# A change to a kernel

A Trainium2 kernel in Tile for eight cores. Each change is traced through the code before it is run; then its result is given, and at the end why.

## The inputs

From the reference program:

~~~python
kernel_name = 'mk_vit_tower_cls_d1_tok_img1024_r4_2eb281'
~~~

The reference program's inputs, by name, type and shape, before any split over the cores:

~~~text
x: bfloat16 [16, 3, 256, 256]
cls_tok: bfloat16 [1, 1, 256]
L0_attn_in_proj_w: bfloat16 [768, 256]
L0_attn_in_proj_b: bfloat16 [768]
L0_attn_out_w: bfloat16 [256, 256]
L0_attn_out_b: bfloat16 [256]
L0_ffn_w1: bfloat16 [1024, 256]
L0_ffn_conv_w: bfloat16 [1024, 1, 3]
L0_ffn_conv_b: bfloat16 [1024]
L0_ffn_w2: bfloat16 [256, 1024]
~~~

## The kernel

This version passes the check below. Parts that the changes do not touch are left out, as marked.

~~~python
import math
from concourse import mybir
DT = mybir.dt
F32, F32R, F16, BF16, I16 = DT.float32, DT.float32r, DT.float16, DT.bfloat16, DT.int16
A = mybir.AluOpType
AF = mybir.ActivationFunctionType
# ... lines 7 to 14 stand in the diff
    nc = tc.nc
    V, S, G, T = nc.vector, nc.scalar, nc.gpsimd, nc.tensor
    out = outs[0]
    with (
        tc.sbuf_pool(name="const", bufs=1) as cp,
        tc.sbuf_pool(name="work", bufs=1) as wp,
        tc.psum_pool(name="psum", bufs=1) as pp,
    ):
        S.preload_act_table_set("natural_log_exp_and_others")
        xt = {}
        for im in range(2):
            for par in range(2):
                t = cp.tile([128, 3, 258], BF16, name=f"x{im}{par}")
                V.memset(t[:, :, 0:1], 0.0)
                V.memset(t[:, :, 257:258], 0.0)
                src = ins["x"][im].rearrange("c (p two) w -> two p c w", two=2)[par]
                (nc.sync if par == 0 else nc.scalar).dma_start(out=t[:, :, 1:257], in_=src)
                xt[im, par] = t
        def ctile(shape, dt, name):
            return cp.tile(shape, dt, name=name)
        jk = ctile([128, 128], F32, "jk")
        G.iota(jk[:], pattern=[[1, 128]], base=0, channel_multiplier=-1, allow_small_or_imprecise_dtypes=True)
        eqm, eq0, eqp = ctile([128, 128], F32, "eqm"), ctile([128, 128], F32, "eq0"), ctile([128, 128], F32, "eqp")
# ... lines 38 to 40 left out
        id16, idb = ctile([128, 128], F16, "id16"), ctile([128, 128], BF16, "idb")
        V.tensor_copy(id16[:], eq0[:])
        V.tensor_copy(idb[:], eq0[:])
        sw = {}
        for nm, base in (("su", eqp), ("s0", eq0), ("sd", eqm)):
            for wgt in {"su": (1, -1, 2), "s0": (1, -1, 2, -2), "sd": (1, -1, -2)}[nm]:
                t = ctile([128, 128], BF16, f"{nm}{wgt}".replace("-", "n"))
                V.tensor_scalar(t[:], base[:], float(wgt), None, A.mult)
                sw[nm, wgt] = t
        di, d16 = {}, {}
        for key, wgt in ((2048, 2048.0), (-1, -1.0), (1, 1.0), (-13, -(2.0 ** -13))):
            di[key] = ctile([128, 128], F32, f"di{key}".replace("-", "n"))
            V.tensor_scalar(di[key][:], eq0[:], wgt, None, A.mult)
        for wgt in (8192, -8192):
            d16[wgt] = ctile([128, 128], F16, f"dh{wgt}".replace("-", "n"))
            V.tensor_scalar(d16[wgt][:], eq0[:], float(wgt), None, A.mult)
        def cbias(val, name):
            t = ctile([128, 1], F32, name)
            V.memset(t[:], float(val))
            return t
        b_r11 = cbias(11 * LN2, "b_r11")
        b_yh = cbias(22 * LN2, "b_yh")
        b_half = cbias(-LN2, "b_half")
        b_eps = cbias(1e-5, "b_eps")
        b_m1536 = cbias(-1536.0, "b_m1536")
# ... lines 66 to 146 stand in the diff
            l, y, yh = sm("sq_l", n), sm("sq_y", n), sm("sq_yh", n)
            S.activation(out=l[:], in_=v, func=AF.Ln)
            S.activation(out=y[:], in_=l[:], func=AF.Exp, scale=-0.5)
            S.activation(out=yh[:], in_=l[:], func=AF.Exp, scale=-0.5, bias=b_half[:])
            s0 = sm("sq_s0", n, F32R)
            V.tensor_tensor(s0[:], v, y[:], A.mult)
            s0f = s0[:].bitcast(F32)
            d, c, s1, e, r1, r2 = (sm("sq_" + k, n) for k in ("d", "c", "s1", "e", "r1", "r2"))
            V.tensor_tensor(c[:], s0f, s0f, A.mult)
            V.tensor_tensor(d[:], v, c[:], A.subtract)
            V.tensor_tensor(c[:], d[:], yh[:], A.mult)
            V.tensor_tensor(s1[:], s0f, c[:], A.add)
            V.tensor_tensor(e[:], s1[:], s0f, A.subtract)
            V.scalar_tensor_tensor(r1[:], s0f, -2.0, e[:], A.mult, A.mult)
            V.tensor_tensor(r1[:], r1[:], d[:], A.add)
            V.tensor_tensor(r2[:], e[:], e[:], A.mult)
            V.tensor_tensor(r1[:], r1[:], r2[:], A.subtract)
            V.tensor_scalar(c[:], s1[:], 1.0 - 2.0 ** -24, None, A.mult)
            V.tensor_tensor(c[:], s1[:], c[:], A.subtract)
            V.tensor_tensor(d[:], s1[:], c[:], A.mult)
            V.tensor_tensor(e[:], r1[:], d[:], A.is_gt)
            V.scalar_tensor_tensor(d[:], d[:], -1.0, r1[:], A.mult, A.is_ge)
            V.tensor_tensor(e[:], e[:], d[:], A.subtract)
            V.tensor_tensor(e[:], e[:], c[:], A.mult)
            res = dst if dst is not None else sm("sq_res", n)[:]
# ... lines 172 to 178 stand in the diff
            return pair4(c, n)
        def pair4(c, n):
            e = wt("pr2", [128, n, 2])
            v = c[:].rearrange("p t (a two) -> p t a two", two=2)
            V.tensor_tensor(e[:].unsqueeze(3), v[:, :, :, 0:1], v[:, :, :, 1:2], A.add)
            r = wt("pr1", [128, n], bufs=4)
# ... lines 185 to 191 stand in the diff
            for j in range(2):
                V.tensor_tensor(c1[:, :, j, :], v[:, :, j, 0, :], v[:, :, j, 1, :], A.add)
            c2 = wt("s16c", [128, n, 4])
            V.tensor_tensor(c2[:], c1[:, :, 0, :], c1[:, :, 1, :], A.add)
            s = pair4(c2, n)
            mean = sm("ln_m", n)
            V.tensor_scalar(mean[:], s[:], 1.0 / 256.0, None, A.mult)
            d, dd = wt("ln_d", [128, n, 256], bufs=1), wt("ln_dd", [128, n, 256], bufs=1)
            for g in range(n):
                V.tensor_scalar(d[:, g, :], h[:, g, :], mean[:, g:g + 1], None, A.subtract)
            S.activation(out=dd[:], in_=d[:], func=AF.Square)
            vs = sum_b32(dd, n)
            ve = sm("ln_ve", n)
            V.tensor_scalar(ve[:], vs[:], 1.0 / 256.0, 1e-5, A.mult, A.add)
            s = sqrt_rn(ve[:], n)
            r, nsl = sm("ln_r", n), sm("ln_nsl", n)
            V.reciprocal(r[:], s[:])
            sh = sm("ln_sh", n, F32R)
            V.tensor_copy(sh[:], s[:])
# ... lines 211 to 219 stand in the diff
                V.tensor_tensor(ql[:], q0[:], qhf, A.subtract)
                V.scalar_tensor_tensor(rr[:], qhf, nsh[:, g:g + 1], d[:, g, :], A.mult, A.add)
                V.scalar_tensor_tensor(rr[:], qhf, nsl[:, g:g + 1], rr[:], A.mult, A.add)
                V.scalar_tensor_tensor(rr[:], ql[:], nsh[:, g:g + 1], rr[:], A.mult, A.add)
                V.scalar_tensor_tensor(rr[:], ql[:], nsl[:, g:g + 1], rr[:], A.mult, A.add)
                V.scalar_tensor_tensor(ln[:, g, :], rr[:], r[:, g:g + 1], q0[:], A.mult, A.add)
            return ln
        def energy(ln, dst, n=2):
            sq = wt("ln_dd", [128, n, 256], bufs=1)
            S.activation(out=sq[:], in_=ln[:], func=AF.Square)
            sqrt_rn(sum_b32(sq, n)[:], n, dst)
        def attention(h, ln):
# ... lines 232 to 259 stand in the diff
                for g in range(2):
                    T.matmul(p_[:, g * 128:(g + 1) * 128], l16[:, g, cs], id16[:], start=True, stop=True)
                T.matmul(p_[:, 256:257], l16c[0:1, cs], ones_h[0:1, 0:1], start=True, stop=True)
                S.activation(out=xT[:, ch, :], in_=p_[:, 0:257], func=AF.Copy)
                p_ = ps()
                T.matmul(p_[:, 0:NSEL], l16[:, 0, cs], P[:, 0, :], start=True, stop=False)
# ... lines 266 to 272 stand in the diff
                    T.matmul(p_[:, 0:257], wT[:, ch, 256 + hc * 128:256 + (hc + 1) * 128], xT[:, ch, :], start=ch == 0, stop=ch == 1)
                S.activation(out=kT[:, hc, :], in_=p_[:, 0:257], func=AF.Identity, bias=bq[:, 2 + hc:3 + hc])
# ... lines 275 to 284 stand in the diff
                for ch in range(2):
# ... lines 286 to 292 stand in the diff
                hc, hh = divmod(u, 2)
# ... lines 294 to 300 stand in the diff
            for g in range(3):
                n = 128 if g < 2 else 1
                p_ = ps()
# ... lines 304 to 321 stand in the diff
            T.matmul(p_[0:NSEL, 0:256], ones_b[:, 0:NSEL], ob[:], start=False, stop=True)
            S.activation(out=os_[0:NSEL, :], in_=p_[0:NSEL, 0:256], func=AF.Copy)
            pd = ps()
# ... lines 325 to 339 stand in the diff
                V.scalar_tensor_tensor(y[:, g, :], df[:], uns[:, g:g + 1], h[:, g, :] if g < 2 else cls_f[:], A.mult, A.add)
                V.tensor_tensor(y[:, g, :], y[:, g, :], p_[:, 0:256], A.add)
            return y
        def quant_scale(amax, n, tag):
            am, i_, sc, iv = (sm(tag + k, n) for k in ("am", "i", "sc", "iv"))
            V.tensor_scalar(am[:], amax, 1e-5, None, A.max)
            V.reciprocal(i_[:], am[:])
            V.tensor_scalar(sc[:], i_[:], 127.0, None, A.mult)
            V.tensor_scalar(iv[:], am[:], 1.0 / 127.0, None, A.mult)
            return sc, iv
        def ffn_in(y):
# ... lines 351 to 353 left out
                V.bn_aggr(mv[:, g, :], st[:, g, :])
            l, rstd = sm("f_l", 3), sm("f_rstd", 3)
            S.activation(out=l[:].unsqueeze(2), in_=mv[:, :, 1:2], func=AF.Ln, bias=b_eps[:])
            S.activation(out=rstd[:], in_=l[:], func=AF.Exp, scale=-0.5)
            z = wt("fz", [128, 3, 256], bufs=1)
            for g in range(3):
                V.tensor_scalar(z[:, g, :], y[:, g, :], mv[:, g, 0:1], rstd[:, g:g + 1], A.subtract, A.mult)
# ... lines 361 to 372 stand in the diff
                cs = slice(ch * 128, (ch + 1) * 128)
                p_ = ps()
                for g in range(2):
                    T.matmul(p_[:, g * 128:(g + 1) * 128], zq[:, g, cs], id16[:], start=True, stop=True)
                T.matmul(p_[:, 256:257], zq[0:1, 2, cs], ones_h[0:1, 0:1], start=True, stop=True)
                V.tensor_copy(xT2[:, ch, 2:258].rearrange("p (i g) -> p g i", g=2), p_[:, 0:256].rearrange("p (g i) -> p g i", g=2))
# ... lines 379 to 425 stand in the diff
            n = math.prod(shape[1:])
            v = arena[:, used[0]:used[0] + n]
            used[0] += n
            if dt != BF16:
                v = v.bitcast(dt)
            return v if len(shape) == 2 else v.rearrange("p (a b) -> p a b", b=shape[2])
        cls_b = cp.tile([128, 256], BF16, name="cls_b")
        nc.sync.dma_start(out=cls_b[:], in_=ins["cls_tok"][0, 0, :].partition_broadcast(128))
        wip = arena_view([128, 6, 256], BF16)
        nc.sync.dma_start(out=wip, in_=ins["L0_attn_in_proj_w"].rearrange("(t p) e -> p t e", p=128))
        wo = arena_view([128, 2, 256], BF16)
        nc.sync.dma_start(out=wo, in_=ins["L0_attn_out_w"].rearrange("(t p) e -> p t e", p=128))
        w1 = arena_view([128, 8, 256], BF16)
        nc.sync.dma_start(out=w1, in_=ins["L0_ffn_w1"].rearrange("(t p) e -> p t e", p=128))
        w2 = arena_view([128, 2, 1024], BF16)
        nc.sync.dma_start(out=w2, in_=ins["L0_ffn_w2"].rearrange("(t p) e -> p t e", p=128))
        bip = cp.tile([128, 6], BF16, name="bip")
        nc.sync.dma_start(out=bip[:], in_=ins["L0_attn_in_proj_b"].rearrange("(t p) -> p t", p=128))
        ob = cp.tile([1, 256], BF16, name="ob")
# ... lines 445 to 452 stand in the diff
        V.memset(ones_h[:], 1.0)
        ones_b = ctile([1, 128], BF16, "ones_b")
        V.memset(ones_b[:], 1.0)
        mean_w = ctile([128, 128], F16, "mean_w")
        V.memset(mean_w[:], 1.0)
        lt = ctile([128, 3, 257], F32, "lt")
        V.memset(lt[:], 0.0)
        V.tensor_scalar(lt[:, 0, 0:128], jk[:], 0.0, None, A.is_lt)
        V.tensor_scalar(lt[:, 0, 128:256], jk[:], 0.0, None, A.is_lt)
        V.tensor_scalar(lt[:, 1, 0:128], jk[:], 0.0, None, A.is_le)
        V.tensor_scalar(lt[:, 1, 128:256], jk[:], 0.0, None, A.is_lt)
        V.memset(lt[:, 0:2, 256:257], 1.0)
        iota27 = ctile([128, NSEL], F32, "iota27")
        G.iota(iota27[:], pattern=[[1, NSEL]], base=0, channel_multiplier=0, allow_small_or_imprecise_dtypes=True)
        pm = ctile([128, 8], F32, "pm")
        G.iota(pm[:], pattern=[[-16, 8]], base=0, channel_multiplier=1, allow_small_or_imprecise_dtypes=True)
        bm1, bmask = ctile([128, 8], F32, "bm1"), ctile([128, 8], F32, "bmask")
# ... lines 470 to 472 left out
        cls_f = ctile([128, 256], F32, "cls_f")
        V.tensor_copy(cls_f[:], cls_b[:])
        bq = ctile([128, 6], F32, "bq")
        V.tensor_copy(bq[:], bip[:])
        bq4 = ctile([128, 2], F32, "bq4")
# ... lines 478 to 481 left out
        for ch in range(2):
# ... lines 483 to 487 left out
        woT = ctile([128, 2, 256], F16, "woT")
        for ch in range(2):
            p_ = ps()
            for j in range(2):
                T.matmul(p_[:, j * 128:(j + 1) * 128], wo[:, j, ch * 128:(ch + 1) * 128], idb[:], start=True, stop=True)
            S.activation(out=woT[:, ch, :], in_=p_[:, 0:256], func=AF.Copy)
        def mean_abs(w_ap, name):
            acc = wp.tile([128, 4], F32, name="wq_acc", bufs=2)
            for j in range(4):
                sc = wp.tile([128, 512], F16, name="wq_scr", bufs=2)
                S.activation(out=sc[:], in_=w_ap[:, j * 512:(j + 1) * 512], func=AF.Abs, accum_out=acc[:, j:j + 1])
            p_ = ps()
            for j in range(4):
                T.matmul(p_[:, 0:1], ones_f[:], acc[:, j:j + 1], start=j == 0, stop=j == 3)
            mw = ctile([128, 1], F32, name)
            V.tensor_scalar(mw[:], p_[:, 0:1], 1.0 / 262144.0, 1e-5, A.mult, A.max)
# ... lines 504 to 514 stand in the diff
        ternary(w1q.rearrange("p t e -> p (t e)"), w1.rearrange("p t e -> p (t e)"), iw1)
        ternary(w2q.rearrange("p t e -> p (t e)"), w2.rearrange("p t e -> p (t e)"), iw2)
        w1k = ctile([128, 3, 2, 1024], F16, "w1k")
        for t in range(8):
            dg = wp.tile([128, 3, 128], F16, name="dg", bufs=2)
            V.tensor_tensor(dg[:], eq0[:].unsqueeze(1).broadcast_to([128, 3, 128]), cwf[:, t, :].unsqueeze(2).broadcast_to([128, 3, 128]), A.mult)
            for ch in range(2):
                p_ = ps()
                T.matmul(p_[:, 0:384], w1q[:, t, ch * 128:(ch + 1) * 128], dg[:].rearrange("p k c -> p (k c)"), start=True, stop=True)
                S.activation(out=w1k[:, :, ch, t * 128:(t + 1) * 128], in_=p_[:, 0:384].rearrange("p (k c) -> p k c", k=3), func=AF.Copy)
        w2T = ctile([128, 8, 256], F16, "w2T")
        for c in range(8):
            p_ = ps()
# ... lines 528 to 537 stand in the diff
        S.activation(out=l16c[:], in_=ln_c[:, 0, :], func=AF.Copy)
        def back(im, h):
# ... lines 540 to 556 stand in the diff
~~~

## The check

Each version is built for the chip and then run in the instruction-level simulator with its race detector on. The run must end, and the outputs must be finite and agree with the reference within bounds. A version can fail by a data race, a semaphore race, a deadlock, NaN or inf, wrong values, a read of memory that it has not written, or a refusal by the build. The simulator fills memory that was never written with NaN and refuses most reads of bytes that still belong to an earlier tile. Tile gives a tile its slot at its first write; tiles of one tag take their slots in the order in which the code first writes them, while other ready work may be reordered; a deadlock over slots is found when the kernel is built.

## Change 1, to the kernel above

~~~diff
--- before.py
+++ after.py
@@ -7,8 +7,10 @@
 AX = mybir.AxisListType
 LN2 = math.log(2.0)
 NSEL = 27
-W = 512
-HB = 3
+CW = 256
+HB = 5
+STEP = 3000
+PSB = {"xy": 2, "re": 3}
 def input_shard_spec():
     return {"x": (("core_a", "core_b", "hbm"), None, None, None)}
 def kernel(tc, ins, outs):
@@ -66,81 +68,175 @@
         def ps(name="big", shape=None, bufs=3):
             return pp.tile(shape or [128, 512], F32, name=name, tag=name, bufs=bufs)
         def wt(name, shape=None, dt=F32, bufs=1):
-            return wp.tile(shape or [128, W], dt, name=name, tag=name, bufs=bufs)
-        def hyp_chunk(im, c):
+            return wp.tile(shape or [128, CW], dt, name=name, tag=name, bufs=bufs)
+        def hyp_ops(im, c, half, hsum):
             xe, xo = xt[im, 0], xt[im, 1]
-            ix, iy = ps("ix", bufs=1), ps("iy", bufs=1)
             R, L, M = slice(2, 258), slice(0, 256), slice(1, 257)
-            for half in range(2):
-                o, o2 = ix[:, half * 256:(half + 1) * 256], iy[:, half * 256:(half + 1) * 256]
-                near, mid = (xo, xe) if half == 0 else (xe, xo)
-                up, dn = ("su", "s0") if half == 0 else ("s0", "sd")
-                taps = ((up, 1, near, R), ("s0", -2, mid, L), (dn, -1, near, L), ("s0", 2, mid, R), (up, -1, near, L), (dn, 1, near, R))
-                for n, (mt, wgt, src, sl) in enumerate(taps):
-                    T.matmul(o, sw[mt, wgt][:], src[:, c, sl], start=n == 0, stop=n == 5)
-                taps = ((dn, -1, L), (dn, -2, M), (up, 1, R), (up, 1, L), (up, 2, M), (dn, -1, R))
-                for n, (mt, wgt, sl) in enumerate(taps):
-                    T.matmul(o2, sw[mt, wgt][:], near[:, c, sl], start=n == 0, stop=n == 5)
-            hb = lambda name, dt=F32, n=HB: wt(name, dt=dt, bufs=n)
-            X, Y, a, al, M1, M2, M3 = (hb("h" + k) for k in ("X", "Y", "a", "al", "M1", "M2", "M3"))
-            ah, Q0, C1 = hb("hah", F32R), hb("hQ0", F16), hb("hC1", I16)
-            ahf = ah[:].bitcast(F32)
-            S.activation(out=X[:], in_=ix[:], func=AF.Abs)
-            S.activation(out=Y[:], in_=iy[:], func=AF.Abs)
-            V.scalar_tensor_tensor(a[:], X[:], 2.0 ** -60, Y[:], A.max, A.max)
-            V.tensor_tensor(X[:], X[:], Y[:], A.min)
-            b = X
-            S.activation(out=Y[:], in_=a[:], func=AF.Ln)
-            S.activation(out=Y[:], in_=Y[:], func=AF.Exp, scale=-1.0, bias=b_r11[:])
-            r11 = Y
-            S.activation(out=ah[:], in_=a[:], func=AF.Copy)
-            G.tensor_tensor(al[:], a[:], ahf, A.subtract)
-            V.tensor_tensor(Q0[:], b[:], r11[:], A.mult)
-            G.tensor_tensor(M1[:], Q0[:], ahf, A.mult)
-            G.tensor_tensor(M2[:], Q0[:], al[:], A.mult)
-            rho = ps("rho", bufs=2)
-            T.matmul(rho[:], di[2048][:], b[:], start=True, stop=False, skip_group_check=True)
-            T.matmul(rho[:], di[-1][:], M1[:], start=False, stop=False, skip_group_check=True)
-            T.matmul(rho[:], di[-1][:], M2[:], start=False, stop=True, skip_group_check=True)
-            V.scalar_tensor_tensor(C1[:], rho[:], 4.0, r11[:], A.mult, A.mult)
-            S.activation(out=M3[:], in_=C1[:], func=AF.Copy)
-            V.tensor_tensor(M1[:], C1[:], ahf, A.mult)
-            G.tensor_tensor(M2[:], C1[:], al[:], A.mult)
-            T.matmul(rho[:], di[-13][:], M1[:], start=False, stop=False, skip_group_check=True)
-            T.matmul(rho[:], di[-13][:], M2[:], start=False, stop=True, skip_group_check=True)
-            V.scalar_tensor_tensor(M1[:], rho[:], 4.0, r11[:], A.mult, A.mult)
-            Ep = ps("E", bufs=1)
-            T.matmul(Ep[:], d16[8192][:], Q0[:], start=True, stop=False)
-            T.matmul(Ep[:], di[1][:], M3[:], start=False, stop=False)
-            T.matmul(Ep[:], di[1][:], M1[:], start=False, stop=False)
-            T.matmul(Ep[:], d16[-8192][:], Q0[:], start=False, stop=True)
-            qq, C, B, t0 = X, Y, M2, al
-            S.activation(out=qq[:], in_=Q0[:], func=AF.Square, scale=2.0 ** -11)
-            S.activation(out=C[:], in_=Ep[:], func=AF.Square, scale=2.0 ** -24)
-            V.scalar_tensor_tensor(B[:], Ep[:], 2.0 ** -34, Q0[:], A.mult, A.mult)
-            V.scalar_tensor_tensor(t0[:], qq[:], 1.0, B[:], A.add, A.add)
-            V.scalar_tensor_tensor(X[:], t0[:], -1.0, qq[:], A.add, A.subtract)
-            G.tensor_tensor(X[:], B[:], X[:], A.subtract)
-            G.tensor_tensor(X[:], X[:], C[:], A.add)
-            V.tensor_tensor(al[:], t0[:], X[:], A.add)
-            t = al
-            S.activation(out=Y[:], in_=t[:], func=AF.Ln)
-            S.activation(out=ah[:], in_=Y[:], func=AF.Exp, scale=0.5)
-            S.activation(out=Y[:], in_=Y[:], func=AF.Exp, scale=-0.5, bias=b_yh[:])
-            s0f, yh, d, e2 = ahf, Y, X, C1
-            S.activation(out=M2[:], in_=s0f, func=AF.Square)
-            V.tensor_tensor(d[:], t[:], M2[:], A.subtract)
-            V.tensor_tensor(e2[:], d[:], yh[:], A.mult)
-            G.tensor_tensor(M1[:], e2[:], s0f, A.mult)
-            S.activation(out=M2[:], in_=e2[:], func=AF.Square, scale=2.0 ** -12)
-            V.scalar_tensor_tensor(M3[:], e2[:], 2.0 ** -23, s0f, A.mult, A.add)
-            V.scalar_tensor_tensor(M1[:], d[:], 2.0 ** 22, M1[:], A.mult, A.subtract)
-            G.tensor_tensor(M1[:], M1[:], M2[:], A.subtract)
-            V.scalar_tensor_tensor(M1[:], M1[:], 2.0 ** -45, yh[:], A.mult, A.mult)
-            V.tensor_tensor(M3[:], M3[:], M1[:], A.add)
-            p = wt("hp", bufs=4)
-            V.tensor_tensor(p[:], a[:], M3[:], A.mult)
-            return p
+            near, mid = (xo, xe) if half == 0 else (xe, xo)
+            up, dn = ("su", "s0") if half == 0 else ("s0", "sd")
+            tx = ((up, 1, near, R), ("s0", -2, mid, L), (dn, -1, near, L), ("s0", 2, mid, R), (up, -1, near, L), (dn, 1, near, R))
+            ty = ((dn, -1, near, L), (dn, -2, near, M), (up, 1, near, R), (up, 1, near, L), (up, 2, near, M), (dn, -1, near, R))
+            tiles, ops = {}, []
+            kinds = {"ah": F32R, "Q0": F16, "C1": I16}
+            def tl(nm):
+                if nm in ("ix", "iy"):
+                    k, j = "xy", nm == "iy"
+                elif nm in ("rho", "E"):
+                    k, j = "re", nm == "E"
+                else:
+                    k, j = nm, None
+                if k not in tiles:
+                    if j is not None:
+                        tiles[k] = ps(k, [128, 2, CW], bufs=PSB[k])
+                    elif k == "p":
+                        tiles[k] = wt("hp", bufs=4)
+                    else:
+                        tiles[k] = wt("h" + k, dt=kinds.get(k, F32), bufs=HB)
+                return tiles[k][:] if j is None else tiles[k][:, int(j), :]
+            def fp(nm):
+                return tl(nm).bitcast(F32) if nm == "ah" else tl(nm)
+            def add(eng, ns, o, ins, fn):
+                ops.append((eng, ns, o, ins, fn))
+            def conv(dst, taps):
+                def go():
+                    for n, (mt, wgt, src, sl) in enumerate(taps):
+                        T.matmul(tl(dst), sw[mt, wgt][:], src[:, c, sl], start=n == 0, stop=n == 5, skip_group_check=True)
+                add("T", 650, dst, (), go)
+            def mm(dst, wgt, src, start=False, stop=False, ns=430):
+                add("T", ns, dst, (src,) if start else (src, dst), lambda: T.matmul(tl(dst), wgt[:], fp(src), start=start, stop=stop, skip_group_check=True))
+            def act(o, i, func, **kw):
+                add("A", 310, o, (i,), lambda: S.activation(out=tl(o), in_=fp(i), func=func, **kw))
+            def tt(o, i, j, op):
+                add("D", 335, o, (i, j), lambda: V.tensor_tensor(tl(o), fp(i), fp(j), op))
+            def gt(o, i, j, op):
+                add("P", 620, o, (i, j), lambda: G.tensor_tensor(tl(o), fp(i), fp(j), op))
+            def stt(o, i, sc, j, op0, op1):
+                add("D", 345, o, (i, j), lambda: V.scalar_tensor_tensor(tl(o), fp(i), sc, fp(j), op0, op1))
+            conv("ix", tx)
+            conv("iy", ty)
+            act("X", "ix", AF.Abs)
+            act("Y", "iy", AF.Abs)
+            stt("a", "X", 2.0 ** -60, "Y", A.max, A.max)
+            tt("X", "X", "Y", A.min)
+            act("Y", "a", AF.Ln)
+            act("Y", "Y", AF.Exp, scale=-1.0, bias=b_r11[:])
+            act("ah", "a", AF.Copy)
+            gt("al", "a", "ah", A.subtract)
+            tt("Q0", "X", "Y", A.mult)
+            gt("M1", "Q0", "ah", A.mult)
+            gt("M2", "Q0", "al", A.mult)
+            mm("rho", di[2048], "X", start=True)
+            mm("rho", di[-1], "M1")
+            mm("rho", di[-1], "M2", stop=True)
+            stt("C1", "rho", 4.0, "Y", A.mult, A.mult)
+            act("M3", "C1", AF.Copy)
+            tt("M1", "C1", "ah", A.mult)
+            gt("M2", "C1", "al", A.mult)
+            mm("rho", di[-13], "M1")
+            mm("rho", di[-13], "M2", stop=True)
+            stt("M1", "rho", 4.0, "Y", A.mult, A.mult)
+            mm("E", d16[8192], "Q0", start=True, ns=107)
+            mm("E", di[1], "M3")
+            mm("E", di[1], "M1")
+            mm("E", d16[-8192], "Q0", stop=True, ns=107)
+            act("X", "Q0", AF.Square, scale=2.0 ** -11)
+            act("Y", "E", AF.Square, scale=2.0 ** -24)
+            stt("M2", "E", 2.0 ** -34, "Q0", A.mult, A.mult)
+            stt("al", "X", 1.0, "M2", A.add, A.add)
+            stt("X", "al", -1.0, "X", A.add, A.subtract)
+            gt("X", "M2", "X", A.subtract)
+            gt("X", "X", "Y", A.add)
+            tt("al", "al", "X", A.add)
+            act("Y", "al", AF.Ln)
+            act("ah", "Y", AF.Exp, scale=0.5)
+            act("Y", "Y", AF.Exp, scale=-0.5, bias=b_yh[:])
+            act("M2", "ah", AF.Square)
+            tt("X", "al", "M2", A.subtract)
+            tt("C1", "X", "Y", A.mult)
+            gt("M1", "C1", "ah", A.mult)
+            act("M2", "C1", AF.Square, scale=2.0 ** -12)
+            stt("M3", "C1", 2.0 ** -23, "ah", A.mult, A.add)
+            stt("M1", "X", 2.0 ** 22, "M1", A.mult, A.subtract)
+            gt("M1", "M1", "M2", A.subtract)
+            stt("M1", "M1", 2.0 ** -45, "Y", A.mult, A.mult)
+            tt("M3", "M3", "M1", A.add)
+            if c == 0:
+                add("D", 335, "sum", ("a", "M3"), lambda: hsum.begin(lambda o: V.tensor_tensor(o, tl("a"), tl("M3"), A.mult)))
+            else:
+                tt("p", "a", "M3", A.mult)
+                add("P", 620, "sum", ("p",), lambda: hsum.add(tl("p")))
+            return ops
+        class ChannelSum:
+            def __init__(self, dst):
+                self.dst, self.acc = dst, None
+            def begin(self, fn):
+                self.acc = wt("hsum", bufs=4)
+                fn(self.acc[:])
+            def add(self, p):
+                last = self.acc is self.dst
+                if not hasattr(self, "n"):
+                    self.n = 0
+                self.n += 1
+                o = self.acc[:] if self.n == 1 else self.dst
+                G.tensor_tensor(o, self.acc[:], p, A.add)
+        def run_chunks(chunks):
+            prog = []
+            ends, free_at = [], {"xy": [], "re": []}
+            for n, ops in enumerate(chunks):
+                wr, rd, base = {}, {}, len(prog)
+                last = {}
+                for e, ns, o, ins, fn in ops:
+                    me, deps = len(prog), set()
+                    for i in ins:
+                        if i in wr:
+                            deps.add(wr[i])
+                    deps.update(rd.get(o, ()))
+                    if o in wr:
+                        deps.add(wr[o])
+                    for k, names in (("xy", ("ix", "iy")), ("re", ("rho", "E"))):
+                        if o in names and k not in last and n >= PSB[k]:
+                            deps.update(free_at[k][n - PSB[k]])
+                        if o in names or set(ins) & set(names):
+                            last.setdefault(k, []).append(me)
+                    if me == base and n >= HB:
+                        deps.add(ends[n - HB])
+                    if o == "sum" and n % 3:
+                        deps.add(ends[n - 1])
+                    deps.discard(me)
+                    prog.append((e, ns, deps, fn, n))
+                    wr[o] = me
+                    rd[o] = []
+                    for i in ins:
+                        rd.setdefault(i, []).append(me)
+                ends.append(len(prog) - 1)
+                for k in free_at:
+                    free_at[k].append(last[k])
+            N = len(prog)
+            succ = [[] for _ in range(N)]
+            for i, (_, _, deps, _, _) in enumerate(prog):
+                for d in deps:
+                    succ[d].append(i)
+            tail = [0] * N
+            for i in reversed(range(N)):
+                same = [tail[j] + 150 for j in succ[i] if prog[j][4] == prog[i][4]]
+                tail[i] = prog[i][1] + max(same, default=0)
+            t = dict.fromkeys("DPAT", 0)
+            fin, left = [0] * N, [len(p[2]) for p in prog]
+            ready = {i: 0 for i in range(N) if not left[i]}
+            order = []
+            while ready:
+                i = min(ready, key=lambda i: (max(ready[i], t[prog[i][0]]), prog[i][4] * STEP - tail[i]))
+                e, ns, _, fn, _ = prog[i]
+                fin[i] = t[e] = max(ready.pop(i), t[e]) + ns
+                order.append(i)
+                for j in succ[i]:
+                    left[j] -= 1
+                    if not left[j]:
+                        ready[j] = max(fin[d] + (150 if prog[d][0] != prog[j][0] else 70) for d in prog[j][2])
+            engines = {mybir.EngineType.PE, mybir.EngineType.Activation, mybir.EngineType.DVE, mybir.EngineType.Pool}
+            with tc.manual_schedule(engines=engines):
+                for i in order:
+                    prog[i][3]()
         def sm(name, n, dt=F32):
             return wp.tile([128, n], dt, name=name, tag=name, bufs=2)
         def sqrt_rn(v, n, dst=None):
@@ -172,7 +268,7 @@
             V.tensor_tensor(res, s1[:], e[:], A.add)
             return res
         def sum_b32(z, n=2):
-            b = wt("b32", [128, n, 8])
+            b = wt("b32", [128, n, 8], bufs=2)
             V.tensor_reduce(b[:], z[:].rearrange("p t (b k) -> p t b k", k=32), AX.X, A.add)
             c = wt("b32c", [128, n, 4])
             V.tensor_tensor(c[:], b[:, :, 0:4], b[:, :, 4:8], A.add)
@@ -185,7 +281,7 @@
             V.tensor_tensor(r[:].unsqueeze(2), e[:, :, 0:1], e[:, :, 1:2], A.add)
             return r
         def layernorm_exact(h, n=2):
-            s16 = wt("s16", [128, n, 16])
+            s16 = wt("s16", [128, n, 16], bufs=2)
             V.tensor_reduce(s16[:], h[:].rearrange("p t (g l) -> p t l g", l=16), AX.X, A.add)
             c1 = wt("s16b", [128, n, 2, 4])
             v = s16[:].rearrange("p t (a two b) -> p t a two b", two=2, b=4)
@@ -211,9 +307,9 @@
             nsh = sm("ln_nsh", n)
             V.tensor_scalar(nsh[:], sh[:].bitcast(F32), -1.0, None, A.mult)
             V.scalar_tensor_tensor(nsl[:], s[:], -1.0, sh[:].bitcast(F32), A.mult, A.add)
-            ln = wt("ln", [128, n, 256])
+            ln = wt("ln", [128, n, 256], bufs=2)
             for g in range(n):
-                q0, qh, ql, rr = wt("dv_q0", [128, 256]), wt("dv_qh", [128, 256], F32R), wt("dv_ql", [128, 256]), wt("dv_r", [128, 256])
+                q0, qh, ql, rr = wt("dv_q0", [128, 256], bufs=2), wt("dv_qh", [128, 256], F32R, bufs=2), wt("dv_ql", [128, 256], bufs=2), wt("dv_r", [128, 256], bufs=2)
                 S.activation(out=q0[:], in_=d[:, g, :], func=AF.Copy, scale=r[:, g:g + 1])
                 S.activation(out=qh[:], in_=d[:, g, :], func=AF.Copy, scale=r[:, g:g + 1])
                 qhf = qh[:].bitcast(F32)
@@ -232,28 +328,28 @@
             en = sm("en", 3)
             energy(ln, en[:, 0:2])
             V.tensor_copy(en[:, 2:3], en_c[:])
-            erow = wt("erow", [128, 257])
+            erow = wt("erow", [128, 257], bufs=2)
             p_ = ps()
             for g in range(2):
-                dg = wt("edg", [128, 128])
+                dg = wt("edg", [128, 128], bufs=2)
                 V.tensor_scalar(dg[:], eq0[:], en[:, g:g + 1], None, A.mult)
                 T.matmul(p_[:, g * 128:(g + 1) * 128], ones_f[:], dg[:], start=True, stop=True)
             V.tensor_copy(erow[:, 0:256], p_[:, 0:256])
             V.tensor_copy(erow[:, 256:257], en[:, 2:3])
             gt, eq, rank = sm("rk_gt", 3), sm("rk_eq", 3), sm("rk", 3)
             for g in range(3):
-                scr = wt("rk_scr", [128, 257])
+                scr = wt("rk_scr", [128, 257], bufs=2)
                 V.tensor_scalar(scr[:], erow[:], en[:, g:g + 1], None, A.is_gt, A.add, accum_out=gt[:, g:g + 1])
                 V.scalar_tensor_tensor(scr[:], erow[:], en[:, g:g + 1], lt[:, g, :], A.is_equal, A.mult, accum_out=eq[:, g:g + 1])
             V.tensor_tensor(rank[:], gt[:], eq[:], A.add)
             uns = sm("uns", 3)
             V.tensor_scalar(uns[:], rank[:], float(NSEL) - 0.5, None, A.is_gt)
-            P = wt("P", [128, 3, NSEL], F16)
+            P = wt("P", [128, 3, NSEL], F16, bufs=2)
             for g in range(3):
                 V.tensor_scalar(P[:, g, :], iota27[:], rank[:, g:g + 1], None, A.is_equal)
-            l16 = wt("l16", [128, 2, 256], F16)
+            l16 = wt("l16", [128, 2, 256], F16, bufs=2)
             S.activation(out=l16[:], in_=ln[:], func=AF.Copy)
-            xT, xs = wt("xT", [128, 2, 257], F16), wt("xs", [128, 2, NSEL], F16)
+            xT, xs = wt("xT", [128, 2, 257], F16, bufs=2), wt("xs", [128, 2, NSEL], F16, bufs=2)
             for ch in range(2):
                 cs = slice(ch * 128, (ch + 1) * 128)
                 p_ = ps()
@@ -266,7 +362,7 @@
                 T.matmul(p_[:, 0:NSEL], l16[:, 1, cs], P[:, 1, :], start=False, stop=False)
                 T.matmul(p_[:, 0:NSEL], l16c[0:1, cs], P[0:1, 2, :], start=False, stop=True)
                 V.tensor_copy(xs[:, ch, :], p_[:, 0:NSEL])
-            kT, qbd = wt("kT", [128, 2, 257], F16), wt("qbd", [128, 2, 8, NSEL], F16)
+            kT, qbd = wt("kT", [128, 2, 257], F16, bufs=2), wt("qbd", [128, 2, 8, NSEL], F16, bufs=2)
             for hc in range(2):
                 p_ = ps()
                 for ch in range(2):
@@ -275,10 +371,10 @@
                 p_ = ps()
                 for ch in range(2):
                     T.matmul(p_[:, 0:NSEL], wT[:, ch, hc * 128:(hc + 1) * 128], xs[:, ch, :], start=ch == 0, stop=ch == 1)
-                qt = wt("qt", [128, NSEL])
+                qt = wt("qt", [128, NSEL], bufs=2)
                 S.activation(out=qt[:], in_=p_[:, 0:NSEL], func=AF.Identity, scale=0.25, bias=bq4[:, hc:hc + 1])
                 V.tensor_tensor(qbd[:, hc], qt[:].unsqueeze(1).broadcast_to([128, 8, NSEL]), bmask[:].unsqueeze(2).broadcast_to([128, 8, NSEL]), A.mult)
-            v16 = wt("v16", [128, 3, 256], F16)
+            v16 = wt("v16", [128, 3, 256], F16, bufs=2)
             for g in range(3):
                 n = 128 if g < 2 else 1
                 p_ = ps()
@@ -286,7 +382,7 @@
                     T.matmul(p_[0:n, 0:256], xT[:, ch, g * 128:g * 128 + n], wT[:, ch, 512:768], start=ch == 0, stop=ch == 1)
                 S.activation(out=v16[0:n, g, :], in_=p_[0:n, 0:256], func=AF.Copy)
             at = wt("at", [128, 3, 16 * NSEL], F16)
-            an = wt("an", [128, 4, 257], F16)
+            an = wt("an", [128, 4, 257], F16, bufs=2)
             R4 = 4 * NSEL
             for u in range(4):
                 p_ = ps()
@@ -294,7 +390,7 @@
                 T.matmul(p_[0:R4, 0:257], qbd[:, hc].rearrange("p h q -> p (h q)")[:, hh * R4:(hh + 1) * R4], kT[:, hc, :], start=True, stop=True)
                 nm, sm_, rs = sm("nm", 1), sm("smx", 1), sm("rs", 1)
                 V.tensor_reduce(nm[0:R4, :], p_[0:R4, 0:257], AX.X, A.max, negate=True)
-                ex = wt("ex", [128, 257])
+                ex = wt("ex", [128, 257], bufs=2)
                 S.activation(out=ex[0:R4, :], in_=p_[0:R4, 0:257], func=AF.Exp, bias=nm[0:R4, :], accum_out=sm_[0:R4, :])
                 V.reciprocal(rs[0:R4, :], sm_[0:R4, :])
                 V.tensor_scalar(an[0:R4, u, :], ex[0:R4, :], rs[0:R4, :], None, A.mult)
@@ -304,18 +400,18 @@
                 for u in range(4):
                     T.matmul(p_[0:n, u * R4:(u + 1) * R4], an[0:R4, u, g * 128:g * 128 + n], id16[0:R4, 0:R4], start=True, stop=True)
                 S.activation(out=at[0:n, g, :], in_=p_[0:n, 0:4 * R4], func=AF.Copy)
-            cT = wt("cT", [128, 2, NSEL], F16)
+            cT = wt("cT", [128, 2, NSEL], F16, bufs=2)
             for hc in range(2):
                 p_ = ps()
                 for g in range(3):
                     n = 128 if g < 2 else 1
                     T.matmul(p_[:, 0:8 * NSEL], v16[0:n, g, hc * 128:(hc + 1) * 128], at[0:n, g, hc * 8 * NSEL:(hc + 1) * 8 * NSEL], start=g == 0, stop=g == 2)
-                mk = wt("mk", [128, 8, NSEL])
+                mk = wt("mk", [128, 8, NSEL], bufs=2)
                 V.tensor_tensor(mk[:], p_[:, 0:8 * NSEL].rearrange("p (h q) -> p h q", h=8), bmask[:].unsqueeze(2).broadcast_to([128, 8, NSEL]), A.mult)
-                cr = wt("cr", [128, NSEL])
+                cr = wt("cr", [128, NSEL], bufs=2)
                 V.tensor_reduce(cr[:], mk[:].rearrange("p h q -> p q h"), AX.X, A.add)
                 V.tensor_scalar(cT[:, hc, :], cr[:], bq[:, 4 + hc:5 + hc], None, A.add)
-            os_ = wt("os", [128, 256], F16)
+            os_ = wt("os", [128, 256], F16, bufs=2)
             p_ = ps()
             for hc in range(2):
                 T.matmul(p_[0:NSEL, 0:256], cT[:, hc, :], woT[:, hc, :], start=hc == 0, stop=False)
@@ -325,15 +421,15 @@
             T.matmul(pd[:, 0:256], mean_w[:], l16[:, 0, :], start=True, stop=False)
             T.matmul(pd[:, 0:256], mean_w[:], l16[:, 1, :], start=False, stop=False)
             T.matmul(pd[:, 0:256], mean_w[0:1, :], l16c[0:1, :], start=False, stop=True)
-            df = wt("df", [128, 256])
+            df = wt("df", [128, 256], bufs=2)
             S.activation(out=df[:], in_=pd[:, 0:256], func=AF.Copy, scale=1.0 / 257.0)
-            PT = wt("PT", [128, 3, 128], F16)
+            PT = wt("PT", [128, 3, 128], F16, bufs=2)
             p_ = ps()
             for g in range(2):
                 T.matmul(p_[0:NSEL, g * 128:(g + 1) * 128], P[:, g, :], id16[:], start=True, stop=True)
             T.matmul(p_[0:NSEL, 256:384], P[0:1, 2, :], ones_h[0:1, :], start=True, stop=True)
             V.tensor_copy(PT[0:NSEL].rearrange("p g t -> p (g t)"), p_[0:NSEL, 0:384])
-            y = wt("y", [128, 3, 256])
+            y = wt("y", [128, 3, 256], bufs=2)
             for g in range(3):
                 p_ = ps()
                 T.matmul(p_[:, 0:256], PT[0:NSEL, g, :], os_[0:NSEL, :], start=True, stop=True)
@@ -361,12 +457,12 @@
             am = sm("f_am", 3)
             V.tensor_reduce(am[:], z[:], AX.X, A.max, apply_absolute_value=True)
             sc, iv = quant_scale(am[:], 3, "f1")
-            xT2 = wt("xT2", [128, 2, 260], F16)
+            xT2 = wt("xT2", [128, 2, 260], F16, bufs=2)
             V.memset(xT2[:, :, 0:1], 0.0)
             V.memset(xT2[:, :, 258:259], 0.0)
             zq = wt("zq", [128, 3, 256], F16)
             for g in range(3):
-                z1 = wt("z1", [128, 256], F16)
+                z1 = wt("z1", [128, 256], F16, bufs=2)
                 V.tensor_scalar(z1[:], z[:, g, :], sc[:, g:g + 1], 1536.0, A.mult, A.add)
                 V.tensor_scalar(zq[:, g, :], z1[:], -1536.0, iv[:, g:g + 1], A.add, A.mult)
             for ch in range(2):
@@ -379,47 +475,57 @@
                 V.tensor_copy(xT2[:, ch, 1:2], p_[:, 256:257])
             return xT2
         def ffn_out(im, y, xT2, mine):
+            gl = wt("gl", [128, 8, 257])
+            m = None
+            for c in range(8):
+                p_ = ps()
+                for ch in range(2):
+                    for k in range(3):
+                        T.matmul(p_[:, 0:257], w1k[:, k, ch, c * 128:(c + 1) * 128], xT2[:, ch, k:k + 257], start=ch == 0 and k == 0, stop=ch == 1 and k == 2)
+                S.activation(out=gl[:, c, :], in_=p_[:, 0:257], func=AF.Silu, scale=mw1[:], bias=cbT[:, c:c + 1])
+                ab = wt("gabs", [128, 257], bufs=2)
+                S.activation(out=ab[:], in_=gl[:, c, :], func=AF.Abs)
+                if m is not None:
+                    V.tensor_tensor(ab[:], ab[:], m[:], A.max)
+                m = ab
+            pt = ps()
+            for g in range(2):
+                T.matmul(pt[:, g * 128:(g + 1) * 128], m[:, 1 + g:257:2], eq0[:], start=True, stop=True)
+            T.matmul(pt[0:1, 256:384], m[:, 0:1], eq0[:], start=True, stop=True)
+            am = sm("f2_am", 3)
+            V.memset(am[:], 1.0)
+            V.tensor_reduce(am[:, 0:2], pt[:, 0:256].rearrange("p (g c) -> p g c", g=2), AX.X, A.max)
+            V.tensor_reduce(am[0:1, 2:3], pt[0:1, 256:384], AX.X, A.max)
+            sc, iv = quant_scale(am[:], 3, "f2")
+            pb = ps()
+            for g in range(2):
+                dgs = wt("dgs", [128, 128], bufs=2)
+                V.tensor_scalar(dgs[:], eq0[:], sc[:, g:g + 1], None, A.mult)
+                T.matmul(pb[:, 1 + g:257:2], ones_f[:], dgs[:], start=True, stop=True)
+            T.matmul(pb[:, 0:1], ones_f[0:1, :], sc[0:1, 2:3], start=True, stop=True)
+            V.tensor_scalar(iv[:], iv[:], mw2[:], None, A.mult)
+            gi, gq = wt("gi", [128, 8, 257], I16), wt("gq", [128, 8, 257], F16)
+            for q in range(4):
+                qs = slice(q * 2, q * 2 + 2)
+                V.tensor_tensor(gi[:, qs, :], gl[:, qs, :], pb[:, 0:257].unsqueeze(1).broadcast_to([128, 2, 257]), A.mult)
+                S.activation(out=gq[:, qs, :], in_=gi[:, qs, :], func=AF.Copy)
             for g in range(3):
                 n = 128 if g < 2 else 1
-                gl = wt("gl", [128, 1024])
-                for nh in range(2):
-                    p_ = ps()
-                    ns = slice(nh * 512, (nh + 1) * 512)
-                    for ch in range(2):
-                        for k in range(3):
-                            c0 = 2 + g + (k - 1) if g < 2 else k
-                            lhs = xT2[:, ch, c0:c0 + 255:2] if g < 2 else xT2[:, ch, c0:c0 + 1]
-                            T.matmul(p_[0:n, :], lhs, w1k[:, k, ch, ns], start=ch == 0 and k == 0, stop=False)
-                    T.matmul(p_[0:n, :], ones_h[0:1, 0:n], cbs[:, ns], start=False, stop=True)
-                    S.activation(out=gl[0:n, ns], in_=p_[0:n, :], func=AF.Silu, scale=mw1[0:n, :])
-                am = sm("f2_am", 1)
-                V.tensor_reduce(am[0:n, :], gl[0:n, :], AX.X, A.max, apply_absolute_value=True)
-                sc, iv = sm("f2_sc", 1), sm("f2_iv", 1)
-                V.tensor_scalar(am[0:n, :], am[0:n, :], 1e-5, None, A.max)
-                V.reciprocal(sc[0:n, :], am[0:n, :])
-                V.tensor_scalar(sc[0:n, :], sc[0:n, :], 127.0, None, A.mult)
-                V.tensor_scalar(iv[0:n, :], am[0:n, :], 1.0 / 127.0, mw2[0:n, :], A.mult, A.mult)
-                gq = wt("gq", [128, 1024], F16)
-                V.tensor_scalar(gq[0:n, :], gl[0:n, :], sc[0:n, :], 1536.0, A.mult, A.add)
-                gT = wt("gT", [128, 8, 128], F16)
-                for q in range(2):
-                    p_ = ps()
-                    for c in range(4):
-                        cc = q * 4 + c
-                        T.matmul(p_[:, c * 128:c * 128 + n], gq[0:n, cc * 128:(cc + 1) * 128], id16[0:n, 0:n], start=True, stop=True)
-                    S.activation(out=gT[:, q * 4:q * 4 + 4, 0:n], in_=p_[:].rearrange("p (c t) -> p c t", c=4)[:, :, 0:n], func=AF.Identity, bias=b_m1536[:])
                 p_ = ps()
                 for c in range(8):
-                    T.matmul(p_[0:n, 0:256], gT[:, c, 0:n], w2T[:, c, :], start=c == 0, stop=c == 7)
-                V.scalar_tensor_tensor(mine[0:n, im, g, :], p_[0:n, 0:256], iv[0:n, :], y[0:n, g, :], A.mult, A.add)
-        def front(im):
-            h = wt("h", [128, 2, 256], bufs=2)
-            pc = [hyp_chunk(im, c) for c in range(3)]
-            s01 = wt("s01")
-            G.tensor_tensor(s01[:], pc[0][:], pc[1][:], A.add)
-            G.tensor_tensor(h[:].rearrange("p g w -> p (g w)"), s01[:], pc[2][:], A.add)
-            return h
-        h0 = front(0)
+                    T.matmul(p_[0:n, 0:256], gq[:, c, 1 + g:257:2] if g < 2 else gq[:, c, 0:1], w2T[:, c, :], start=c == 0, stop=c == 7)
+                V.scalar_tensor_tensor(mine[0:n, g, :], p_[0:n, 0:256], iv[0:n, g:g + 1], y[0:n, g, :], A.mult, A.add)
+        def fronts(ims):
+            hs, chunks = [], []
+            for im in ims:
+                h = wt("h", [128, 2, 256], bufs=2)
+                hs.append(h)
+                for half in range(2):
+                    acc = ChannelSum(h[:, half, :])
+                    chunks += [hyp_ops(im, c, half, acc) for c in range(3)]
+            run_chunks(chunks)
+            return hs
+        h0, h1 = fronts((0, 1))
         arena = cp.tile([128, 8 * 1536], BF16, name="arena", tag="arena")
         used = [0]
         def arena_view(shape, dt):
@@ -445,8 +551,8 @@
         nc.sync.dma_start(out=ob[:], in_=ins["L0_attn_out_b"].rearrange("(o e) -> o e", o=1))
         cw = cp.tile([128, 8, 3], BF16, name="cw")
         nc.sync.dma_start(out=cw[:], in_=ins["L0_ffn_conv_w"].rearrange("(t p) o k -> p t (o k)", p=128))
-        cb = cp.tile([1, 1024], BF16, name="cb")
-        nc.sync.dma_start(out=cb[:], in_=ins["L0_ffn_conv_b"].rearrange("(o e) -> o e", o=1))
+        cb = cp.tile([128, 8], BF16, name="cb")
+        nc.sync.dma_start(out=cb[:], in_=ins["L0_ffn_conv_b"].rearrange("(t p) -> p t", p=128))
         ones_f = ctile([128, 128], F32, "ones_f")
         V.memset(ones_f[:], 1.0)
         ones_h = ctile([128, 128], F16, "ones_h")
@@ -504,11 +610,12 @@
             iw = ctile([128, 1], F32, name + "_i")
             V.reciprocal(iw[:], mw[:])
             return mw, iw
+        tern = arena_view([128, 2048], F16)
         def ternary(dst, src, iw):
-            t1 = wp.tile([128, 2048], F16, name="tern", tag="tern", bufs=1)
-            V.tensor_scalar(t1[:], src, iw[:], 1536.0, A.mult, A.add)
-            V.tensor_scalar(t1[:], t1[:], 1535.0, 1537.0, A.max, A.min)
-            V.tensor_scalar(dst, t1[:], -1536.0, None, A.add)
+            t1 = tern
+            V.tensor_scalar(t1, src, iw[:], 1536.0, A.mult, A.add)
+            V.tensor_scalar(t1, t1, 1535.0, 1537.0, A.max, A.min)
+            V.tensor_scalar(dst, t1, -1536.0, None, A.add)
         mw1, iw1 = mean_abs(w1.rearrange("p t e -> p (t e)"), "mw1")
         mw2, iw2 = mean_abs(w2.rearrange("p t e -> p (t e)"), "mw2")
         w1q, w2q = arena_view([128, 8, 256], F16), arena_view([128, 2, 1024], F16)
@@ -528,10 +635,11 @@
             for j in range(2):
                 T.matmul(p_[:, j * 128:(j + 1) * 128], w2q[:, j, c * 128:(c + 1) * 128], id16[:], start=True, stop=True)
             S.activation(out=w2T[:, c, :], in_=p_[:, 0:256], func=AF.Copy)
-        cbs = ctile([1, 1024], F16, "cbs")
-        V.tensor_scalar(cbs[:], cb[:], iw1[0:1, :], None, A.mult)
-        mine = ctile([128, 2, 3, 256], BF16, "mine")
-        V.memset(mine[:, :, 2, :], 0.0)
+        cbT = ctile([128, 8], F32, "cbT")
+        V.tensor_copy(cbT[:], cb[:])
+        mine = [ctile([128, 3, 256], BF16, f"mine{i}") for i in range(2)]
+        for t in mine:
+            V.memset(t[:, 2, :], 0.0)
         en_c, l16c = ctile([128, 1], F32, "en_c"), ctile([128, 256], F16, "l16c")
         ln_c = layernorm_exact(cls_f[:].unsqueeze(1), 1)
         energy(ln_c, en_c[:], 1)
@@ -540,17 +648,18 @@
             ln = layernorm_exact(h)
             y = attention(h, ln)
             xT2 = ffn_in(y)
-            ffn_out(im, y, xT2, mine)
+            ffn_out(im, y, xT2, mine[im])
         back(0, h0)
-        h1 = front(1)
-        back(1, h1)
-        every = cp.tile([128, 8, 1536], BF16, name="every", tag="arena")
-        with tc.collective(replica_groups=[list(range(8))], shared_outs=[every[:]], sems=1) as cc:
-            (recv,) = cc.sems
-            cc.remote_dma_broadcast_einops(every[:], mine[:].rearrange("p i g w -> p (i g w)"), remote_sem=recv, repeat="R p f -> S p R f")
-            cc.wait_inc(recv, 16, acquire=[every[:]])
-        ev = every[:].rearrange("p r (i g w) -> p r i g w", i=2, g=3)
-        for g in range(2):
-            dst = out.rearrange("b t w -> t b w")[1 + g:257:2] if g == 0 else out.rearrange("b t w -> t b w")[2:257:2]
-            (nc.sync if g == 0 else nc.scalar).dma_start(out=dst.rearrange("p (r i) w -> p r i w", i=2), in_=ev[:, :, :, g, :])
-        nc.sync.dma_start(out=out[:, 0:1, :].rearrange("(r i) t w -> t r i w", i=2), in_=ev[0:1, :, :, 2, :])
+        every = cp.tile([128, 2, 8, 768], BF16, name="every", tag="arena")
+        with tc.collective(replica_groups=[list(range(8))], shared_outs=[every[:]], sems=2) as cc:
+            for im in range(2):
+                if im:
+                    back(1, h1)
+                e = every[:, im]
+                cc.remote_dma_broadcast_einops(e, mine[im][:].rearrange("p g w -> p (g w)"), remote_sem=cc.sems[im], repeat="R p f -> S p R f")
+                cc.wait_inc(cc.sems[im], 16, acquire=[e])
+                ev = e.rearrange("p r (g w) -> p r g w", g=3)
+                dst = out.rearrange("(r i) t w -> i t r w", i=2)[im]
+                for g in range(2):
+                    (nc.sync if g == 0 else nc.scalar).dma_start(out=dst[1 + g:257:2], in_=ev[:, :, g, :])
+                nc.sync.dma_start(out=dst[0:1], in_=ev[0:1, :, 2, :])
~~~

### Trace

1. The diff, hunk by hunk.
 - Constants: `CW = 256`, `HB = 5`, `STEP`, `PSB = {"xy": 2, "re": 3}`.
 - `hyp_chunk` becomes `hyp_ops`. ix/iy share one PSUM tile of tag "xy", and rho/E share one of tag "re". Twelve half-chunks, plus `ChannelSum`.
 - `run_chunks`: a list scheduler whose order is emitted under `tc.manual_schedule`.
 - Many work tags go to `bufs=2`.
 - `ffn_out`: transposed layout, with tiles gl, gabs, dgs, gi, gq.
 - `fronts` replaces `front`; both images go first.
 - `cb` becomes [128, 8], `tern` moves into the arena, `cbT` replaces `cbs`, and `mine` splits in two.
 - The collective is split in two with `sems=2`; `every` is [128, 2, 8, 768].

2. PSUM space. An "xy" tile is 2·256·4 = 2048 bytes, one bank, and a "re" tile is the same. With "big" at 3, the banks are 2 + 3 + 3 = 8. This closes at exactly eight.

3. Arena. Counted in BF16 columns: wip 1536, wo 512, w1 2048, w2 2048, tern 2048, w1q 2048, w2q 2048, total 12288 = 8·1536. `every` needs 2·8·768 = 12288. Both fit. `n` counts columns, and F16 has the same width, so `bitcast` keeps the shape.

4. Dependencies in `run_chunks`. Each op gets `deps` from `wr` of its inputs, `rd` and `wr` of its output, plus slot edges. The slot edges come from `if o in names and k not in last and n >= PSB[k]` and `if me == base and n >= HB`.
 The first two ops of a chunk are `conv("ix", tx)` and `conv("iy", ty)`. For ix, `last` has no "xy", so it receives `free_at["xy"][n - 2]`, and being `base` it also receives `ends[n - 5]`. It then executes `last.setdefault(k, []).append(me)`.
 For iy, `k not in last` is false, `me == base` is false, `ins` is `()`, and neither `wr` nor `rd` holds "iy". Its `deps` is empty. So `left` is 0 and `ready = {i: 0 ...}` holds iy0 to iy11 at time 0. Is that harmful?

5. First trips on "T". The key is `(max(ready, t), n*STEP - tail)`. ix0 runs 0-650, iy0 to 1300, ix1 to 1950, iy1 to 2600. X0 and Y0 are selected by 1450, so ix2 is ready at about 1910. ix2 and iy2 then tie in start and have equal tails, since both lead through an Abs into `a`; iy2 stands earlier in the dict and goes first. This alone is harmless: `tl("iy")` creates the tile, and chunk 0's readers have already been emitted.

6. Middle trips. ix5 waits on `ends[0]`, the last op of chunk 0. The chain of chunk 0 has roughly 35 links, most of them 310 to 620 plus 70 or 150, and ends no sooner than about 17900. iy5, iy6, iy7 and later wait on nothing and are taken whenever "T" has no better-ranked ready op. The start-up load on "T" is heavy, so iy7 may or may not precede ix5.
 The steady load settles the question. Per chunk "T" costs 1300 + 5·430 + 107 + 430 + 430 + 107 = 4524. "D" has about 17 ops of 335-345, near 5800. "D" therefore paces the chunks, and "T" has over 1 µs free per chunk. The ix convs stay gated by `ends[n - 5]`, while each free span takes another 650 ns iy. Within a few chunks the iy ops run two or more chunks ahead of the gated ix, for example iy9 before ix7, which waits for the end of chunk 2.

7. What that order does to slots. "xy" has two slots, and tiles take them at first write in code order. Suppose iy9 is emitted while ix7 is not. Tile 7 (first written by iy7) still awaits ix7 on TensorE and the later Abs reads X7, Y7. iy9 first-writes tile 9, which needs a slot held by tile 7 or 8. Both are unfinished, because ix8 is also behind.
 `manual_schedule` lists PE among its engines, so the PE order is the emitted one: iy9 precedes ix7. iy9 waits for the release of a tile whose release needs ix7 or ix8, and these stand behind iy9 on the same queue. That is a cycle. The estimates in ns set only which index triggers it.

8. The "re" tile has the same hole. `mm("E", d16[8192], "Q0", start=True, ns=107)` has `ins = (src,)`, so its only edge is to Q0. The edge to `free_at["re"][n - 3]` goes to rho's first matmul alone. At start-up, with five chunks bunched, E4's opening matmul may be emitted before chunk 1's last E matmul and claim a slot that tile 1 still holds. This is a second possible cycle.

9. The bits of the shared bank. rho is columns 0-255 and E columns 256-511 of one bank. The Trainium skill's PSUM page states that a `first_mm` matmul clears the written bits over the whole 2 KiB bank in its quadrants, and that a later matmul without the flag then overwrites. May E's start come before rho's accumulation ends?
 For chunk 0, Q0 ends at about 3820, so E's start is ready at about 3970. `mm("rho", di[-1], "M1")` needs M1 from a 620 ns Pool op, so it is ready no sooner than about 4740. A "T" op lasts at most 650, so "T" becomes free in between and chunk 0's rank wins. E's start goes first. rho's `start=False` matmul then overwrites the `2048·X` term, and C1 is taken from `-M1-M2`. The numbers would be badly wrong, without any error raised. This is certain for a run, but it needs a build that succeeds.

10. ix and iy in one bank: each conv is an unbroken run of six matmuls, and a later `start` clears only bits, not data. The finished sum stays. This is sound in either order.

11. Sum order. For c = 1, 2 the `"sum"` op takes `ends[n - 1]`, so begin, add, add stay ordered. `ChannelSum.add` writes `acc` and then `dst`. Chunks 0, 3, 6, 9 begin a fresh `hsum`, with four bufs for four halves. This closes.

12. `ffn_out`. The channel chunk is on partitions, and `cbT` is written by `V.tensor_copy(cbT[:], cb[:])` as the Silu bias. Formerly cb/mw1 was added before the scale mw1, so the value matches. `am` rows 1-127 of column 2 are set by `V.memset(am[:], 1.0)`. `ab` and `m` alternate over two slots. The `pb` columns 1, 3, … and 2, 4, … plus column 0 cover all 257, each with its own complete matmul.

13. The collective. Each half has its own semaphore and destination slice, and `acquire=[e]` precedes the output DMAs. `mine[im]` rows 1-127 of group 2 are zeroed by `V.memset(t[:, 2, :], 0.0)`. No fault appears.

14. Weighing. Step 9 is certain for any run, but is met only in simulation. Steps 6 and 7 show ungated iy writes outrunning two slots on a fixed PE order, and a slot cycle is found when the kernel is built, so it is met first. Which chunk triggers it rests on estimated times, but the spare time on "T" makes it very likely. The forecast is a deadlock over the "xy" slots, with wrong values as the fallback.

Verdict before the run: it deadlocks (chance of passing: 4 in 100).

### Result

The version was refused by the build.

~~~text
ValueError: Not enough space for pool "work" with 144.53125 kb per partition, max_allocated=0 in MemoryType.SB. There was 139.59375 kb per partition left
Pool allocated at kernel.py:22
~~~

## Trying a fix

The message asks 144.53125 kb per partition for pool "work"; 139.59375 kb is what was left for it, so 4.9375 kb is missing. `HB = 5` sets this off, together with the many new `bufs=2`. A front chunk's eight four-byte tags take 1 kb each at `CW = 256`, and Q0 and C1 take 0.5 kb each: 9 kb per chunk in flight, 45 kb at five. A repair must free 4.9375 kb. `HB = 4` frees 9 kb, leaves every doubled tag of the back half alone, and the edge `ends[n - HB]` follows it. The build stopped before steps 6 to 9 of the trace could show. Their shared slip is mended too: a write to a pair tile that its chunk already uses takes no edge from those uses, so iy and E's opening matmul float free.

~~~diff
--- before.py
+++ after.py
@@ -9,5 +9,5 @@
 NSEL = 27
 CW = 256
-HB = 5
+HB = 4
 STEP = 3000
 PSB = {"xy": 2, "re": 3}
@@ -195,5 +195,7 @@
                         deps.add(wr[o])
                     for k, names in (("xy", ("ix", "iy")), ("re", ("rho", "E"))):
-                        if o in names and k not in last and n >= PSB[k]:
+                        if o in names and k in last:
+                            deps.update(last[k])
+                        elif o in names and n >= PSB[k]:
                             deps.update(free_at[k][n - PSB[k]])
                         if o in names or set(ins) & set(names):
~~~

The pool falls to about 135.5 kb, under 139.59375. iy follows ix and so inherits its slot and chunk gates; E starts after rho's last use, so its start clears no bits that rho still needs. At most two "xy", three "re" and four chunks' work tiles are then open in the emitted order, and "hp" and "hsum" with four slots suffice. The new edges point backwards in the list, so no cycle arises. The unrun tail, `back(1, h1)` inside the collective, remains the main risk. Chance of passing: 72 in 100.

The patched version was refused by the build.

~~~text
(TensorTensor: I-309)Source Kernel "test_kernel:timed_kernel"File "kernel.py",line 112 [INTERNAL_ERROR] [NCC_IBIR766] Instruction I-309 (TensorTensor) cannot run on engine Pool: the Pool engine does not support a mixed int/float TensorTensor (in0=int16, in1=float32). This is an instruction-specific engine requirement. Please check if the opcode is allowed to run on this engine with this exact instruction configuration. - Please open a support ticket at https:/issues/new. You may also be able to obtain more information using the 'XLA_IR_DEBUG' and 'XLA_HLO_DEBUG' environment variables.
~~~

### A second try, on top of the first

The space refusal is gone: this message comes from a later stage, so the first cure held that far, and the build names another fault that it hid. A Pool TensorTensor has in0=int16 and in1=float32, which Pool is said not to support. Line 112, counted from the diff's header, is the body of `gt`. `kinds` makes only C1 I16, and two printed calls hand it over: `gt("M2", "C1", "al", A.mult)` and `gt("M1", "C1", "ah", A.mult)`. The old chunk printed the same pairs on `G`, and the printed code does not show why those passed. The repair must keep int16 off Pool. M3 already holds C1 as float32, so the first product reads M3 and stays there. The second has no such copy and goes to Vector, which already multiplies C1 by ah.

~~~diff
--- before.py
+++ after.py
@@ -132,5 +132,5 @@
             act("M3", "C1", AF.Copy)
             tt("M1", "C1", "ah", A.mult)
-            gt("M2", "C1", "al", A.mult)
+            gt("M2", "M3", "al", A.mult)
             mm("rho", di[-13], "M1")
             mm("rho", di[-13], "M2", stop=True)
@@ -154,5 +154,5 @@
             tt("X", "al", "M2", A.subtract)
             tt("C1", "X", "Y", A.mult)
-            gt("M1", "C1", "ah", A.mult)
+            tt("M1", "C1", "ah", A.mult)
             act("M2", "C1", AF.Square, scale=2.0 ** -12)
             stt("M3", "C1", 2.0 ** -23, "ah", A.mult, A.add)
~~~

An int16 value is exact in float32, so both products keep their values. `act("M3", "C1", AF.Copy)` stands before the first call, and the scheduler adds the M3 edge by name; M3's later overwrite waits for this read through `rd`. No tile or byte is added. The remaining Pool calls have F32 or F16 inputs, a pair that the message does not name. What is unrun is the simulation: values, and the second `back` inside the collective. Chance of passing: 77 in 100.

The patched version passed the check.

The run confirms that the space and Pool refusals are cured for the check; the patched version was not run on a chip. `HB = 4` gives up one chunk in flight, and one product moves from Pool to Vector. The `last[k]` edges, tested by no run alone, also hold E back until rho's last read. "a write to a pair tile that its chunk already uses takes no edge from those uses" is too wide: rho's later matmuls had edges through `wr` and `rd`.

## Why change 1 failed

The build reserves every tag of pool "work" at its size times its `bufs` for the whole kernel, so tags of the front and back halves add up even though their uses lie apart in time. The first refusal states the total. Before the change most back-half tags held one buffer, and `gl` and `gq` were half as wide.

Change 1 saved about 11 KiB on the front chunks and moved `tern` to the arena. It spent more: about 25 KiB on tags set to `bufs=2`, with further growth from `gl`, `gi` and `gq`. Five chunks in flight left no room for that.

The second cause comes from the next refusal, which says of instruction I-309 in this version that Pool does not support a TensorTensor with in0=int16 and in1=float32. Nothing printed shows what let the same operand pair pass before the change. The patched version keeps the integer tile off Pool with unchanged values.

On a chip. The build refuses this version, so no program exists and nothing reaches a chip.

The trace in hindsight. No step added up the "work" pool. Steps 2 and 3 counted PSUM and the arena, and step 1 listed "Many work tags go to `bufs=2`" without following it. Step 14 then put a slot cycle first, although the refused pool came before any scheduling fault could show.

The total can nearly be formed: the printed "work" tiles alone come to about 140 KiB before padding and small statistics tiles. No step looked at the dtypes that `gt` hands to Pool either, with C1 as I16; the old chunk did the same, so the diff gave little cause to.

The faults of steps 6 to 9 were never run by themselves. The ungated `iy` is a real hole in `deps`, but the cycle rests on estimated times. Step 9's shared rho/E bank follows from the emitted order and the Trainium skill's zero-region rule; "certain" still leaned on the scheduler's times. Its "Q0 ends at about 3820" is too early: the Ln write to Y waits for the `A.min` that reads Y, so by the listed costs Q0 ends no sooner than 3985. M1 shifts with it, and the gap in which E's start can go first stays. The patched version closes both holes and passes, which does not show that either would have failed.

To carry over. When a change doubles `bufs` on many SBUF tags or widens work tiles, add up bytes times buffers for each pool and compare with what the other pools leave, before studying the schedule. A PSUM count and an arena count do not cover this. A refused build shows one fault at a time, so check operand dtypes against their engine too.
